# A change to a kernel

A Trainium2 kernel in raw Bass. Each change is traced through the code before it is run; then its result is given, and at the end why.

## The inputs

From the reference program:

~~~python
kernel_name = 'mk_dlrm_tower_d1_rec_r8_f8fbd5'
~~~

The reference program's inputs, by name, type and shape:

~~~text
r_dense_x: float32 [512, 128]
ids: int32 [512, 26]
tbl_0: float32 [1000, 128]
tbl_1: float32 [1250, 128]
tbl_2: float32 [12500, 128]
tbl_3: float32 [125000, 128]
tbl_4: float32 [1250, 128]
tbl_5: float32 [1000, 128]
tbl_6: float32 [1250, 128]
tbl_7: float32 [1250, 128]
tbl_8: float32 [1000, 128]
tbl_9: float32 [12500, 128]
tbl_10: float32 [1250, 128]
tbl_11: float32 [12500, 128]
tbl_12: float32 [1000, 128]
tbl_13: float32 [12500, 128]
tbl_14: float32 [12500, 128]
tbl_15: float32 [1000, 128]
tbl_16: float32 [12500, 128]
tbl_17: float32 [12500, 128]
tbl_18: float32 [12500, 128]
tbl_19: float32 [1000, 128]
tbl_20: float32 [1250, 128]
tbl_21: float32 [1000, 128]
tbl_22: float32 [1250, 128]
tbl_23: float32 [1250, 128]
tbl_24: float32 [1000, 128]
tbl_25: float32 [1250, 128]
W_top1: float32 [479, 512]
b_top1: float32 [512]
W_top2: float32 [512, 256]
b_top2: float32 [256]
W_top3: float32 [256, 1]
~~~

## The kernel

This version passes the check below.

~~~python
from contextlib import ExitStack
import concourse.bass as bass
from concourse import mybir
F32 = mybir.dt.float32
BF16 = mybir.dt.bfloat16
F16 = mybir.dt.float16
I32 = mybir.dt.int32
ALU = mybir.AluOpType
ACT = mybir.ActivationFunctionType
P = 128
B, D = 512, 128
FIELDS = 26
VECS = FIELDS + 1
QUAD = 32
TILES = B // P
PICKED = [0, 5, 8, 12]
SMALL = 1000
ROWS_EACH = 8
SP_ROWS = SMALL // ROWS_EACH
PARTS = 3
GATHERED = [f for f in range(FIELDS) if f not in PICKED]
K = len(PICKED)
ORDER = PICKED + [FIELDS] + GATHERED
EARLY = 16
E_BLOCKS = [list(range(k, min(k + 4, EARLY))) for k in range(K, EARLY, 4)]
L_BLOCKS = [list(range(k, min(k + 4, VECS))) for k in range(EARLY, VECS, 4)]
BLOCKS = E_BLOCKS + L_BLOCKS
NE, NB = len(E_BLOCKS), len(BLOCKS)
FIELD_CUT = ORDER[EARLY]
GROUP = P // QUAD
GROUPS = P // GROUP
HOLDS = QUAD // EARLY
E_STEPS = EARLY // (GROUP * HOLDS)
L_STEPS = (VECS - EARLY + GROUP - 1) // GROUP
STEPS = E_STEPS + L_STEPS
FILL = 16
HALVES = GROUPS // FILL
FILLS = 2 * HALVES
N1, N2 = 512, 256
C1, C2 = N1 // P, N2 // P
def build(nc, x, ids, picked_ids, picked_tables, tables, w1_pairs, w1_dense, b1, w2, b2, w3, out):
    x_v = x.rearrange("(p t) d -> p t d", t=TILES)
    ids_v = ids.rearrange("(p t) f -> p t f", t=TILES)
    with ExitStack() as ctx:
        def sb(name, shape, dt=F32):
            return ctx.enter_context(nc.sbuf_tensor(name, shape, dt))
        def pb(name, shape):
            return ctx.enter_context(nc.psum_tensor(name, shape, F32))
        def sem(name):
            return ctx.enter_context(nc.semaphore(name))
        row_no = sb("row_no", [P, ROWS_EACH])
        ids_all = sb("ids_all", [P, 2, B], I32)
        ids_f = sb("ids_f", [P, 2, B], F16)
        hot = sb("hot", [P, 2, ROWS_EACH, B], BF16)
        tbl = sb("tbl", [P, 2, ROWS_EACH, D])
        rest = sb("rest", [P, 2, ROWS_EACH, D])
        part = sb("part", [P, 2, PARTS, ROWS_EACH, D], BF16)
        found = sb("found", [D, K, B])
        ident = sb("ident", [P, P])
        idx = sb("idx", [P, FIELDS], I32)
        rows = sb("rows", [P, VECS - K, D])
        xt = sb("xt", [D, P, QUAD])
        zt = sb("zt", [P, STEPS, P])
        w1p_sb = sb("w1p_sb", [P, STEPS, N1])
        w1d_sb = sb("w1d_sb", [P, N1])
        w2_sb = sb("w2_sb", [P, C1, N2])
        w3_sb = sb("w3_sb", [P, C2])
        b1_sb = sb("b1_sb", [P, C1])
        b2_sb = sb("b2_sb", [P, C2])
        h1 = sb("h1", [P, C1, P])
        h2 = sb("h2", [P, C2, P])
        y_sb = sb("y_sb", [P, TILES])
        tp = pb("tp", [P, 2, 4, P])
        gram = pb("gram", [P, 2, FILL, 64])
        ps1 = pb("ps1", [P, C1, P])
        ps2 = pb("ps2", [P, 4, P])
        s_sp = sem("sp_cleared")
        s_pool = sem("pool_cleared")
        s_zero = sem("ident_zeroed")
        s_ident = sem("ident_ready")
        s_no = sem("row_no_ready")
        s_pad = sem("pads_zeroed")
        s_ids = [sem(f"picked_ids_in_{i}") for i in range(2)]
        s_tbl = [sem(f"picked_table_in_{i}") for i in range(2)]
        s_idf = sem("ids_converted")
        s_hi = sem("part_0_ready")
        s_rest = sem("rest_ready")
        s_mid = sem("part_1_ready")
        s_lo = sem("part_2_ready")
        s_hot = sem("one_hot_ready")
        s_look = sem("looked_up")
        s_found = sem("found_copied")
        s_idx = [sem("idx_low_in"), sem("idx_high_in")]
        s_dense = sem("dense_in")
        s_rows = [sem(f"rows_in_{k}") for k in range(NB)]
        s_w1 = sem("w1_in")
        s_w2 = sem("w2_in")
        s_tr = [sem(f"transposed_{k}") for k in range(NB)]
        s_xt = sem("xt_blocks_ready")
        s_xp = sem("xt_picked_ready")
        s_gram = sem("gram_ready")
        s_za = sem("z_copied_act")
        s_zv = sem("z_copied_dve")
        s_l1 = sem("layer1_ready")
        s_h1 = sem("h1_ready")
        s_l2 = sem("layer2_ready")
        s_ua = sem("upper_z_copied_act")
        s_uv = sem("upper_z_copied_dve")
        s_h2 = sem("h2_ready")
        s_l3 = sem("layer3_ready")
        s_y = sem("y_ready")
        s_out = sem("out_written")
        block = ctx.enter_context(nc.Block())
        gathers = [16 * sum(ORDER[p] < FIELDS for p in blk) for blk in BLOCKS]
        def z_copies(eng, copy, t, f, samples, upper, done):
            b0 = GROUP * FILL * (f % HALVES)
            early = f < HALVES
            cols = EARLY if early else GROUP * L_STEPS
            steps = slice(0, E_STEPS) if early else slice(E_STEPS, STEPS)
            for half in (1, 0) if early else (0,):
                height = EARLY if early and half == 0 else QUAD
                if early and half == 0:
                    eng.wait_ge(upper, HALVES * t + (f + 1))
                for s in samples:
                    for q in range(GROUP):
                        first = s * cols + GROUP * half + q
                        last = copy(
                            zt[QUAD * q:QUAD * q + height, steps,
                               b0 + s:b0 + GROUP * FILL:GROUP].rearrange("p j g -> p g j"),
                            gram[QUAD * s:QUAD * s + height, f % 2, :,
                                 first:(s + 1) * cols:GROUP * HOLDS if early else GROUP])
                if half == 1:
                    last.then_inc(upper, 1)
            last.then_inc(done, 1)
        @block.sync
        def _(sp):
            def early_loads(t):
                sp.dma_start(idx[:, 0:FIELD_CUT], ids_v[:, bass.ds(t, 1), 0:FIELD_CUT]).then_inc(s_idx[0], 16)
                sp.dma_start(rows[:, 0, :], x_v[:, bass.ds(t, 1), :]).then_inc(s_dense, 16)
            def late_loads(t):
                sp.dma_start(idx[:, FIELD_CUT:], ids_v[:, bass.ds(t, 1), FIELD_CUT:]).then_inc(s_idx[1], 16)
            early_loads(0)
            late_loads(0)
            for k in range(K):
                if k >= 2:
                    sp.wait_ge(s_hot, k - 1)
                sp.dma_start(ids_all[:, k % 2, :],
                             picked_ids[k:k + 1, :].to_broadcast([P, B])).then_inc(s_ids[k % 2], 16)
                if k >= 2:
                    sp.wait_ge(s_rest, k - 1)
                sp.dma_start(tbl[0:SP_ROWS, k % 2],
                             picked_tables[k].rearrange("(p c) d -> p c d", c=ROWS_EACH)).then_inc(s_tbl[k % 2], 16)
            sp.dma_start(w1p_sb[:, :, :], w1_pairs).then_inc(s_w1, 16)
            sp.dma_start(w1d_sb[:, :], w1_dense).then_inc(s_w1, 16)
            sp.dma_start(w2_sb[:, :, :], w2.rearrange("(c p) n -> p c n", p=P)).then_inc(s_w2, 16)
            sp.dma_start(w3_sb[:, :], w3).then_inc(s_w2, 16)
            sp.dma_start(b1_sb[:, :], b1).then_inc(s_w2, 16)
            sp.dma_start(b2_sb[:, :], b2).then_inc(s_w2, 16)
            with sp.Fori(1, TILES) as t:
                for k in range(NE):
                    sp.wait_ge(s_tr[k], t + 1)
                sp.sem_inc(s_sp, 1)
                early_loads(t)
                for k in range(NE, NB):
                    sp.wait_ge(s_tr[k], t + 1)
                sp.sem_inc(s_sp, 1)
                late_loads(t)
            sp.wait_ge(s_y, TILES + 1)
            sp.dma_start(out.rearrange("(p t) o -> p (t o)", t=TILES), y_sb[:, :]).then_inc(s_out, 16)
            sp.wait_ge(s_out, 16)
        @block.gpsimd
        def _(pool):
            pool.iota(row_no[:, :], [[1, ROWS_EACH]], base=0, channel_multiplier=ROWS_EACH,
                      allow_small_or_imprecise_dtypes=True).then_inc(s_no, 1)
            pool.memset(ident[:, :], 0.0).then_inc(s_zero, 1)
            pool.wait_ge(s_zero, 1)
            pool.affine_select(out=ident[:, :], in_=ident[:, :], compare_op=ALU.not_equal, fill=1.0,
                               base=0, pattern=[[-1, P]], channel_multiplier=1).then_inc(s_ident, 1)
            with pool.Fori(0, TILES) as t:
                for k, blk in enumerate(BLOCKS):
                    if k in (0, NE):
                        pool.wait_ge(s_idx[k // NE], 16 * t + 16)
                        for m in (range(NE) if k == 0 else range(NE, NB)):
                            pool.wait_ge(s_tr[m], t + 1)
                        pool.sem_inc(s_pool, 1)
                    for p in blk:
                        f = ORDER[p]
                        if f < FIELDS:
                            pool.indirect_dma_start(
                                rows[:, p - K, :], None, tables[f][:, :],
                                bass.IndirectOffsetOnAxis(ap=idx[:, f:f + 1], axis=0),
                            ).then_inc(s_rows[k], 16)
        @block.scalar
        def _(act):
            def copy(dst, src):
                return act.activation(dst, src, ACT.Copy)
            act.sem_inc(s_za, 1)
            act.sem_inc(s_h1, 1)
            act.sem_inc(s_y, 1)
            for k in range(K):
                i = k % 2
                act.wait_ge(s_ids[i], 16 * (k // 2 + 1))
                copy(ids_f[:, i, :], ids_all[:, i, :]).then_inc(s_idf, 1)
                act.wait_ge(s_tbl[i], 16 * (k // 2 + 1))
                if k >= 2:
                    act.wait_ge(s_look, k - 1)
                copy(part[0:SP_ROWS, i, 0], tbl[0:SP_ROWS, i]).then_inc(s_hi, 1)
                act.wait_ge(s_rest, k + 1)
                copy(part[0:SP_ROWS, i, 1], rest[0:SP_ROWS, i]).then_inc(s_mid, 1)
                if k >= 1:
                    act.wait_ge(s_look, k)
                    copy(found[:, k - 1, :], gram[:, (k - 1) % 2, 0:8, :].rearrange("d a b -> d (a b)")).then_inc(s_found, 1)
            act.wait_ge(s_look, K)
            copy(found[:, K - 1, :], gram[:, (K - 1) % 2, 0:8, :].rearrange("d a b -> d (a b)")).then_inc(s_found, 1)
            act.wait_ge(s_found, K)
            act.wait_ge(s_w2, 64)
            with act.Fori(0, TILES) as t:
                act.wait_ge(s_gram, FILLS * t + 1)
                for half in range(HOLDS):
                    last = copy(xt[:, :, half * EARLY:half * EARLY + K].rearrange("d b k -> d k b"),
                                found[:, :, bass.ds(t * P, P)])
                last.then_inc(s_xp, 1)
                act.wait_ge(s_l1, t + 1)
                for f in range(FILLS):
                    act.wait_ge(s_gram, FILLS * t + (f + 2))
                    z_copies(act, copy, t, f, (0, 1), s_ua, s_za)
                act.wait_ge(s_l1, t + 2)
                for c in range(C1):
                    act.activation(h1[:, c, :], ps1[:, c, :], ACT.Relu, bias=b1_sb[:, c:c + 1]).then_inc(s_h1, 1)
                act.wait_ge(s_l2, t + 1)
                for c in range(C2):
                    act.activation(h2[:, c, :], ps2[:, c, :], ACT.Relu, bias=b2_sb[:, c:c + 1]).then_inc(s_h2, 1)
                act.wait_ge(s_l3, t + 1)
                copy(y_sb[:, bass.ds(t, 1)], ps2[:, C2, 0:1]).then_inc(s_y, 1)
        @block.vector
        def _(dve):
            dve.sem_inc(s_xt, 1)
            dve.sem_inc(s_zv, 1)
            dve.memset(xt[:, :, VECS:VECS + 1], 0.0).then_inc(s_pad, 1)
            dve.wait_ge(s_no, 1)
            for k in range(K):
                i = k % 2
                dve.wait_ge(s_idf, k + 1)
                if k >= 2:
                    dve.wait_ge(s_look, k - 1)
                for c in range(ROWS_EACH):
                    last = dve.tensor_scalar(hot[0:SP_ROWS, i, c, :], ids_f[0:SP_ROWS, i, :],
                                             row_no[0:SP_ROWS, c:c + 1], None, ALU.is_equal)
                last.then_inc(s_hot, 1)
                dve.wait_ge(s_hi, k + 1)
                dve.tensor_tensor(rest[0:SP_ROWS, i], tbl[0:SP_ROWS, i], part[0:SP_ROWS, i, 0],
                                  ALU.subtract).then_inc(s_rest, 1)
                dve.wait_ge(s_mid, k + 1)
                dve.tensor_tensor(part[0:SP_ROWS, i, 2], rest[0:SP_ROWS, i], part[0:SP_ROWS, i, 1],
                                  ALU.subtract).then_inc(s_lo, 1)
            with dve.Fori(0, TILES) as t:
                def xt_block(k):
                    dve.wait_ge(s_tr[k], t + 2)
                    blk = BLOCKS[k]
                    src = tp[:, k % 2, 0:len(blk), :].rearrange("d f b -> d b f")
                    if k < NE:
                        dst = xt[:, :, :].rearrange("d b (r v) -> d b r v", r=HOLDS)[:, :, :, blk[0]:blk[-1] + 1]
                        src = src.unsqueeze(2).broadcast_to([D, P, HOLDS, len(blk)])
                    else:
                        dst = xt[:, :, blk[0]:blk[-1] + 1]
                    dve.tensor_copy(dst, src).then_inc(s_xt, 1)
                def z_fill(f):
                    dve.wait_ge(s_gram, FILLS * t + (f + 2))
                    z_copies(dve, dve.tensor_copy, t, f, (2, 3), s_uv, s_zv)
                dve.wait_ge(s_gram, FILLS * t + 1)
                for k in range(NE):
                    xt_block(k)
                dve.wait_ge(s_l1, t + 1)
                for f in range(HALVES):
                    z_fill(f)
                for k in range(NE, NB):
                    xt_block(k)
                for f in range(HALVES, FILLS):
                    z_fill(f)
        @block.tensor
        def _(pe):
            for k in range(NB):
                pe.sem_inc(s_tr[k], 1)
            pe.sem_inc(s_gram, 1)
            pe.sem_inc(s_l1, 1)
            for k in range(K):
                i = k % 2
                pe.wait_ge(s_hot, k + 1)
                if k >= 2:
                    pe.wait_ge(s_found, k - 1)
                for n, ready in enumerate((s_hi, s_mid, s_lo)):
                    pe.wait_ge(ready, k + 1)
                    for c in range(ROWS_EACH):
                        last = pe.matmul(gram[:, i, 0:8, :].rearrange("d a b -> d (a b)"),
                                         part[0:SP_ROWS, i, n, c, :], hot[0:SP_ROWS, i, c, :],
                                         start=n == 0 and c == 0, stop=n == PARTS - 1 and c == ROWS_EACH - 1)
                last.then_inc(s_look, 1)
            pe.wait_ge(s_ident, 1)
            pe.wait_ge(s_found, K)
            pe.wait_ge(s_pad, 1)
            pe.wait_ge(s_w1, 32)
            pe.wait_ge(s_w2, 64)
            with pe.Fori(0, TILES) as t:
                def transposes(k):
                    if k == 0:
                        pe.wait_ge(s_dense, 16 * t + 16)
                    pe.wait_ge(s_rows[k], gathers[k] * t + gathers[k])
                    pe.wait_ge(s_xt, NB * t + (1 if k < 2 else k))
                    for i, p in enumerate(BLOCKS[k]):
                        last = pe.transpose(tp[:, k % 2, i, :], rows[:, p - K, :], ident[:, :])
                    last.then_inc(s_tr[k], 1)
                def products(f):
                    prev = FILLS * t + (1 if f < 2 else f)
                    pe.wait_ge(s_za, prev)
                    pe.wait_ge(s_zv, prev)
                    v0, v1 = (0, EARLY) if f < HALVES else (EARLY, EARLY + GROUP * L_STEPS)
                    for g in range(FILL):
                        b0 = ((f % HALVES) * FILL + g) * GROUP
                        last = pe.matmul(
                            gram[:, f % 2, g, 0:GROUP * (v1 - v0)].rearrange("p (s v) -> p s v", s=GROUP),
                            xt[:, b0:b0 + GROUP, :].rearrange("d s v -> d (s v)"),
                            xt[:, b0:b0 + GROUP, v0:v1], start=True, stop=True)
                    last.then_inc(s_gram, 1)
                def layer1(steps, first):
                    for c in range(C1):
                        if first:
                            pe.matmul(ps1[:, c, :], w1d_sb[:, c * P:(c + 1) * P], xt[:, :, K],
                                      start=c == 0, stop=False, skip_group_check=True)
                        for j in steps:
                            last = pe.matmul(ps1[:, c, :], w1p_sb[:, j, c * P:(c + 1) * P], zt[:, j, :],
                                             start=False, stop=j == STEPS - 1, skip_group_check=True)
                    return last
                for k in range(NE):
                    transposes(k)
                pe.wait_ge(s_xt, NB * t + (NE + 1))
                pe.wait_ge(s_xp, t + 1)
                for f in range(HALVES):
                    products(f)
                for k in range(NE, NB):
                    transposes(k)
                pe.wait_ge(s_h1, C1 * t + 1)
                pe.wait_ge(s_za, FILLS * t + (HALVES + 1))
                pe.wait_ge(s_zv, FILLS * t + (HALVES + 1))
                layer1(range(E_STEPS), True)
                pe.wait_ge(s_xt, NB * t + (NB + 1))
                for f in range(HALVES, FILLS):
                    products(f)
                pe.wait_ge(s_za, FILLS * t + (FILLS + 1))
                pe.wait_ge(s_zv, FILLS * t + (FILLS + 1))
                layer1(range(E_STEPS, STEPS), False).then_inc(s_l1, 1)
                pe.wait_ge(s_h1, C1 * t + (C1 + 1))
                pe.wait_ge(s_y, t + 1)
                for c in range(C2):
                    for j in range(C1):
                        last = pe.matmul(ps2[:, c, :], w2_sb[:, j, c * P:(c + 1) * P], h1[:, j, :],
                                         start=j == 0, stop=j == C1 - 1)
                last.then_inc(s_l2, 1)
                pe.wait_ge(s_h2, C2 * t + C2)
                for c in range(C2):
                    last = pe.matmul(ps2[:, C2, 0:1], h2[:, c, :], w3_sb[:, c:c + 1], start=c == 0, stop=c == C2 - 1)
                last.then_inc(s_l3, 1)
def pair_rows():
    row = {}
    for i in range(VECS):
        for j in range(i + 1, VECS):
            row[i, j] = len(row)
    nothing = VECS * (VECS - 1) // 2 + D
    out = [[nothing] * STEPS for _ in range(P)]
    for q in range(GROUP):
        for r in range(QUAD):
            for j in range(STEPS):
                if j < E_STEPS:
                    a, b = r % EARLY, GROUP * (HOLDS * j + r // EARLY) + q
                else:
                    a, b = r, EARLY + GROUP * (j - E_STEPS) + q
                if a < b < VECS:
                    out[QUAD * q + r][j] = row[min(ORDER[a], ORDER[b]), max(ORDER[a], ORDER[b])]
    return out
def kernel(**inputs):
    import numpy as np
    import concourse.bacc as bacc
    from concourse.bass_utils import run_bass_kernel_spmd as run
    nc = bacc.Bacc("TRN2", target_bir_lowering=False, num_devices=1)
    arrays = {}
    def give(name, a):
        arrays[name] = np.ascontiguousarray(a)
        return nc.dram_tensor(name, a.shape, mybir.dt.from_np(arrays[name].dtype), kind="ExternalInput").ap()
    w1 = np.asarray(inputs["W_top1"])
    padded = np.concatenate([w1, np.zeros((1, N1), w1.dtype)])
    ids = np.asarray(inputs["ids"])
    args = [
        give("x", inputs["r_dense_x"]), give("ids", ids),
        give("picked_ids", ids.reshape(P, TILES, FIELDS)[:, :, PICKED].transpose(2, 1, 0).reshape(K, B)),
        give("picked_tables", np.stack([np.asarray(inputs[f"tbl_{f}"]) for f in PICKED])),
        {f: give(f"tbl_{f}", inputs[f"tbl_{f}"]) for f in GATHERED},
        give("w1_pairs", padded[np.array(pair_rows())]),
        give("w1_dense", w1[-D:]),
        give("b1", np.asarray(inputs["b_top1"]).reshape(C1, P).T),
        give("w2", inputs["W_top2"]),
        give("b2", np.asarray(inputs["b_top2"]).reshape(C2, P).T),
        give("w3", np.asarray(inputs["W_top3"]).reshape(C2, P).T),
    ]
    out = nc.dram_tensor("y", (B, 1), F32, kind="ExternalOutput").ap()
    build(nc, *args, out)
    return run(nc, [arrays], core_ids=[0]).results[0]["y"]
~~~

## The check

Each version is built for the chip and then run in the instruction-level simulator with its race detector on. The run must end, and the outputs must be finite and agree with the reference within bounds. A version can fail by a data race, a semaphore race, a deadlock, NaN or inf, wrong values, a read of memory that it has not written, or a refusal by the build. The simulator fills memory that was never written with NaN and refuses most reads of bytes that still belong to an earlier tile. The race detector takes semaphore waits and drains, with what follows from them, as order. Queue order serves between TensorE's matmuls and transposes, except in the row-tile case below; on another engine it does not order a compute instruction's write after an earlier compute instruction's read, whatever the distance. It also counts as data races, when nothing orders them, two engines on one PSUM bank and 32-partition quadrant, reads included; two matmuls from different row tiles of one tiling mode into one bank and quadrant; and two Pool instructions in which different Q7 cores both read or both write the same 16 partitions, the cores being counted from each operand's start partition. A wait on an engine's compute instruction covers its earlier compute instructions. Most reads of SBUF or PSUM bytes last written under another tensor's name are refused, padding included.

## Change 1, to the kernel above

~~~diff
--- before.py
+++ after.py
@@ -21,25 +21,22 @@
 GATHERED = [f for f in range(FIELDS) if f not in PICKED]
 K = len(PICKED)
 ORDER = PICKED + [FIELDS] + GATHERED
-EARLY = 16
-E_BLOCKS = [list(range(k, min(k + 4, EARLY))) for k in range(K, EARLY, 4)]
-L_BLOCKS = [list(range(k, min(k + 4, VECS))) for k in range(EARLY, VECS, 4)]
-BLOCKS = E_BLOCKS + L_BLOCKS
-NE, NB = len(E_BLOCKS), len(BLOCKS)
-FIELD_CUT = ORDER[EARLY]
+AHEAD = K + 1
+BLOCKS = [list(range(k, min(k + 4, VECS))) for k in range(AHEAD, VECS, 4)]
+NB = len(BLOCKS)
+LOW = NB // 2
+FIELD_CUT = ORDER[BLOCKS[LOW][0]]
 GROUP = P // QUAD
 GROUPS = P // GROUP
-HOLDS = QUAD // EARLY
-E_STEPS = EARLY // (GROUP * HOLDS)
-L_STEPS = (VECS - EARLY + GROUP - 1) // GROUP
-STEPS = E_STEPS + L_STEPS
-FILL = 16
-HALVES = GROUPS // FILL
-FILLS = 2 * HALVES
+STEPS = (VECS + GROUP - 1) // GROUP
+COLS = STEPS * GROUP
+SPARE = QUAD - VECS
+XROWS = GROUP * SPARE * STEPS
+FILL = 8
+FILLS = GROUPS // FILL
 N1, N2 = 512, 256
 C1, C2 = N1 // P, N2 // P
-def build(nc, x, ids, picked_ids, picked_tables, tables, w1_pairs, w1_dense, b1, w2, b2, w3, out):
-    x_v = x.rearrange("(p t) d -> p t d", t=TILES)
+def build(nc, x_t, ids, picked_ids, picked_tables, tables, w1, b1, w2, b2, w3, out):
     ids_v = ids.rearrange("(p t) f -> p t f", t=TILES)
     with ExitStack() as ctx:
         def sb(name, shape, dt=F32):
@@ -55,14 +52,13 @@
         tbl = sb("tbl", [P, 2, ROWS_EACH, D])
         rest = sb("rest", [P, 2, ROWS_EACH, D])
         part = sb("part", [P, 2, PARTS, ROWS_EACH, D], BF16)
-        found = sb("found", [D, K, B])
+        found = sb("found", [D, AHEAD, B])
         ident = sb("ident", [P, P])
         idx = sb("idx", [P, FIELDS], I32)
-        rows = sb("rows", [P, VECS - K, D])
+        rows = sb("rows", [P, VECS - AHEAD, D])
         xt = sb("xt", [D, P, QUAD])
         zt = sb("zt", [P, STEPS, P])
-        w1p_sb = sb("w1p_sb", [P, STEPS, N1])
-        w1d_sb = sb("w1d_sb", [P, N1])
+        w1_sb = sb("w1_sb", [P, STEPS, N1])
         w2_sb = sb("w2_sb", [P, C1, N2])
         w3_sb = sb("w3_sb", [P, C2])
         b1_sb = sb("b1_sb", [P, C1])
@@ -71,7 +67,7 @@
         h2 = sb("h2", [P, C2, P])
         y_sb = sb("y_sb", [P, TILES])
         tp = pb("tp", [P, 2, 4, P])
-        gram = pb("gram", [P, 2, FILL, 64])
+        gram = pb("gram", [P, 2, FILL, P])
         ps1 = pb("ps1", [P, C1, P])
         ps2 = pb("ps2", [P, 4, P])
         s_sp = sem("sp_cleared")
@@ -92,6 +88,7 @@
         s_found = sem("found_copied")
         s_idx = [sem("idx_low_in"), sem("idx_high_in")]
         s_dense = sem("dense_in")
+        s_spare = sem("spare_rows_in")
         s_rows = [sem(f"rows_in_{k}") for k in range(NB)]
         s_w1 = sem("w1_in")
         s_w2 = sem("w2_in")
@@ -104,43 +101,34 @@
         s_l1 = sem("layer1_ready")
         s_h1 = sem("h1_ready")
         s_l2 = sem("layer2_ready")
-        s_ua = sem("upper_z_copied_act")
-        s_uv = sem("upper_z_copied_dve")
         s_h2 = sem("h2_ready")
         s_l3 = sem("layer3_ready")
         s_y = sem("y_ready")
         s_out = sem("out_written")
         block = ctx.enter_context(nc.Block())
-        gathers = [16 * sum(ORDER[p] < FIELDS for p in blk) for blk in BLOCKS]
-        def z_copies(eng, copy, t, f, samples, upper, done):
-            b0 = GROUP * FILL * (f % HALVES)
-            early = f < HALVES
-            cols = EARLY if early else GROUP * L_STEPS
-            steps = slice(0, E_STEPS) if early else slice(E_STEPS, STEPS)
-            for half in (1, 0) if early else (0,):
-                height = EARLY if early and half == 0 else QUAD
-                if early and half == 0:
-                    eng.wait_ge(upper, HALVES * t + (f + 1))
-                for s in samples:
-                    for q in range(GROUP):
-                        first = s * cols + GROUP * half + q
-                        last = copy(
-                            zt[QUAD * q:QUAD * q + height, steps,
-                               b0 + s:b0 + GROUP * FILL:GROUP].rearrange("p j g -> p g j"),
-                            gram[QUAD * s:QUAD * s + height, f % 2, :,
-                                 first:(s + 1) * cols:GROUP * HOLDS if early else GROUP])
-                if half == 1:
-                    last.then_inc(upper, 1)
+        gathers = [16 * len(blk) for blk in BLOCKS]
+        def z_copies(copy, f, samples, done):
+            b0 = GROUP * FILL * f
+            for s in samples:
+                for q in range(GROUP):
+                    last = copy(
+                        zt[QUAD * q:QUAD * q + VECS, :, b0 + s:b0 + GROUP * FILL:GROUP].rearrange("p j g -> p g j"),
+                        gram[QUAD * s:QUAD * s + VECS, f % 2, :, s * COLS + q:(s + 1) * COLS:GROUP])
             last.then_inc(done, 1)
         @block.sync
         def _(sp):
-            def early_loads(t):
+            def low_ids(t):
                 sp.dma_start(idx[:, 0:FIELD_CUT], ids_v[:, bass.ds(t, 1), 0:FIELD_CUT]).then_inc(s_idx[0], 16)
-                sp.dma_start(rows[:, 0, :], x_v[:, bass.ds(t, 1), :]).then_inc(s_dense, 16)
-            def late_loads(t):
+            def high_ids(t):
                 sp.dma_start(idx[:, FIELD_CUT:], ids_v[:, bass.ds(t, 1), FIELD_CUT:]).then_inc(s_idx[1], 16)
-            early_loads(0)
-            late_loads(0)
+            def spare_rows(t):
+                for q in range(GROUP):
+                    n = SPARE * STEPS
+                    sp.dma_start(zt[QUAD * q + VECS:QUAD * (q + 1), :, :],
+                                 x_t[n * q:n * (q + 1), bass.ds(t, 1), :].rearrange("(i j) t b -> i (j t) b", j=STEPS)
+                                 ).then_inc(s_spare, 16)
+            low_ids(0)
+            high_ids(0)
             for k in range(K):
                 if k >= 2:
                     sp.wait_ge(s_hot, k - 1)
@@ -150,21 +138,25 @@
                     sp.wait_ge(s_rest, k - 1)
                 sp.dma_start(tbl[0:SP_ROWS, k % 2],
                              picked_tables[k].rearrange("(p c) d -> p c d", c=ROWS_EACH)).then_inc(s_tbl[k % 2], 16)
-            sp.dma_start(w1p_sb[:, :, :], w1_pairs).then_inc(s_w1, 16)
-            sp.dma_start(w1d_sb[:, :], w1_dense).then_inc(s_w1, 16)
+            sp.dma_start(found[:, K, :], x_t[0:D].rearrange("d t b -> d (t b)")).then_inc(s_dense, 16)
+            sp.dma_start(w1_sb[:, :, :], w1).then_inc(s_w1, 16)
+            spare_rows(0)
             sp.dma_start(w2_sb[:, :, :], w2.rearrange("(c p) n -> p c n", p=P)).then_inc(s_w2, 16)
             sp.dma_start(w3_sb[:, :], w3).then_inc(s_w2, 16)
             sp.dma_start(b1_sb[:, :], b1).then_inc(s_w2, 16)
             sp.dma_start(b2_sb[:, :], b2).then_inc(s_w2, 16)
             with sp.Fori(1, TILES) as t:
-                for k in range(NE):
+                for k in range(LOW):
                     sp.wait_ge(s_tr[k], t + 1)
                 sp.sem_inc(s_sp, 1)
-                early_loads(t)
-                for k in range(NE, NB):
+                low_ids(t)
+                for k in range(LOW, NB):
                     sp.wait_ge(s_tr[k], t + 1)
                 sp.sem_inc(s_sp, 1)
-                late_loads(t)
+                high_ids(t)
+                sp.wait_ge(s_l1, t)
+                sp.sem_inc(s_sp, 1)
+                spare_rows(t)
             sp.wait_ge(s_y, TILES + 1)
             sp.dma_start(out.rearrange("(p t) o -> p (t o)", t=TILES), y_sb[:, :]).then_inc(s_out, 16)
             sp.wait_ge(s_out, 16)
@@ -178,25 +170,21 @@
                                base=0, pattern=[[-1, P]], channel_multiplier=1).then_inc(s_ident, 1)
             with pool.Fori(0, TILES) as t:
                 for k, blk in enumerate(BLOCKS):
-                    if k in (0, NE):
-                        pool.wait_ge(s_idx[k // NE], 16 * t + 16)
-                        for m in (range(NE) if k == 0 else range(NE, NB)):
+                    if k in (0, LOW):
+                        pool.wait_ge(s_idx[k // LOW], 16 * t + 16)
+                        for m in (range(LOW) if k == 0 else range(LOW, NB)):
                             pool.wait_ge(s_tr[m], t + 1)
                         pool.sem_inc(s_pool, 1)
                     for p in blk:
                         f = ORDER[p]
-                        if f < FIELDS:
-                            pool.indirect_dma_start(
-                                rows[:, p - K, :], None, tables[f][:, :],
-                                bass.IndirectOffsetOnAxis(ap=idx[:, f:f + 1], axis=0),
-                            ).then_inc(s_rows[k], 16)
+                        pool.indirect_dma_start(
+                            rows[:, p - AHEAD, :], None, tables[f][:, :],
+                            bass.IndirectOffsetOnAxis(ap=idx[:, f:f + 1], axis=0),
+                        ).then_inc(s_rows[k], 16)
         @block.scalar
         def _(act):
             def copy(dst, src):
                 return act.activation(dst, src, ACT.Copy)
-            act.sem_inc(s_za, 1)
-            act.sem_inc(s_h1, 1)
-            act.sem_inc(s_y, 1)
             for k in range(K):
                 i = k % 2
                 act.wait_ge(s_ids[i], 16 * (k // 2 + 1))
@@ -209,34 +197,44 @@
                 copy(part[0:SP_ROWS, i, 1], rest[0:SP_ROWS, i]).then_inc(s_mid, 1)
                 if k >= 1:
                     act.wait_ge(s_look, k)
-                    copy(found[:, k - 1, :], gram[:, (k - 1) % 2, 0:8, :].rearrange("d a b -> d (a b)")).then_inc(s_found, 1)
+                    copy(found[:, k - 1, :], gram[:, (k - 1) % 2, 0:4, :].rearrange("d a b -> d (a b)")).then_inc(s_found, 1)
             act.wait_ge(s_look, K)
-            copy(found[:, K - 1, :], gram[:, (K - 1) % 2, 0:8, :].rearrange("d a b -> d (a b)")).then_inc(s_found, 1)
+            copy(found[:, K - 1, :], gram[:, (K - 1) % 2, 0:4, :].rearrange("d a b -> d (a b)")).then_inc(s_found, 1)
             act.wait_ge(s_found, K)
+            act.wait_ge(s_dense, 16)
             act.wait_ge(s_w2, 64)
-            with act.Fori(0, TILES) as t:
-                act.wait_ge(s_gram, FILLS * t + 1)
-                for half in range(HOLDS):
-                    last = copy(xt[:, :, half * EARLY:half * EARLY + K].rearrange("d b k -> d k b"),
-                                found[:, :, bass.ds(t * P, P)])
-                last.then_inc(s_xp, 1)
+            def hidden2(t):
+                act.wait_ge(s_l2, t)
+                for c in range(C2):
+                    act.activation(h2[:, c, :], ps2[:, c, :], ACT.Relu, bias=b2_sb[:, c:c + 1]).then_inc(s_h2, 1)
+            def result(t):
+                act.wait_ge(s_l3, t)
+                copy(y_sb[:, bass.ds(t - 1, 1)], ps2[:, C2, 0:1]).then_inc(s_y, 1)
+            def tile(t, follows):
+                if follows:
+                    act.wait_ge(s_gram, FILLS * t)
+                copy(xt[:, :, 0:AHEAD].rearrange("d b k -> d k b"),
+                     found[:, :, bass.ds(t * P, P)]).then_inc(s_xp, 1)
+                if follows:
+                    act.wait_ge(s_l1, t)
+                for f in range(FILLS):
+                    act.wait_ge(s_gram, FILLS * t + (f + 1))
+                    z_copies(copy, f, (0, 1), s_za)
+                if follows:
+                    hidden2(t)
                 act.wait_ge(s_l1, t + 1)
-                for f in range(FILLS):
-                    act.wait_ge(s_gram, FILLS * t + (f + 2))
-                    z_copies(act, copy, t, f, (0, 1), s_ua, s_za)
-                act.wait_ge(s_l1, t + 2)
                 for c in range(C1):
                     act.activation(h1[:, c, :], ps1[:, c, :], ACT.Relu, bias=b1_sb[:, c:c + 1]).then_inc(s_h1, 1)
-                act.wait_ge(s_l2, t + 1)
-                for c in range(C2):
-                    act.activation(h2[:, c, :], ps2[:, c, :], ACT.Relu, bias=b2_sb[:, c:c + 1]).then_inc(s_h2, 1)
-                act.wait_ge(s_l3, t + 1)
-                copy(y_sb[:, bass.ds(t, 1)], ps2[:, C2, 0:1]).then_inc(s_y, 1)
+                if follows:
+                    result(t)
+            tile(0, False)
+            with act.Fori(1, TILES) as t:
+                tile(t, True)
+            hidden2(TILES)
+            result(TILES)
         @block.vector
         def _(dve):
-            dve.sem_inc(s_xt, 1)
-            dve.sem_inc(s_zv, 1)
-            dve.memset(xt[:, :, VECS:VECS + 1], 0.0).then_inc(s_pad, 1)
+            dve.memset(xt[:, :, VECS:QUAD], 0.0).then_inc(s_pad, 1)
             dve.wait_ge(s_no, 1)
             for k in range(K):
                 i = k % 2
@@ -253,36 +251,25 @@
                 dve.wait_ge(s_mid, k + 1)
                 dve.tensor_tensor(part[0:SP_ROWS, i, 2], rest[0:SP_ROWS, i], part[0:SP_ROWS, i, 1],
                                   ALU.subtract).then_inc(s_lo, 1)
-            with dve.Fori(0, TILES) as t:
-                def xt_block(k):
+            def tile(t, follows):
+                if follows:
+                    dve.wait_ge(s_gram, FILLS * t)
+                for k, blk in enumerate(BLOCKS):
                     dve.wait_ge(s_tr[k], t + 2)
-                    blk = BLOCKS[k]
-                    src = tp[:, k % 2, 0:len(blk), :].rearrange("d f b -> d b f")
-                    if k < NE:
-                        dst = xt[:, :, :].rearrange("d b (r v) -> d b r v", r=HOLDS)[:, :, :, blk[0]:blk[-1] + 1]
-                        src = src.unsqueeze(2).broadcast_to([D, P, HOLDS, len(blk)])
-                    else:
-                        dst = xt[:, :, blk[0]:blk[-1] + 1]
-                    dve.tensor_copy(dst, src).then_inc(s_xt, 1)
-                def z_fill(f):
-                    dve.wait_ge(s_gram, FILLS * t + (f + 2))
-                    z_copies(dve, dve.tensor_copy, t, f, (2, 3), s_uv, s_zv)
-                dve.wait_ge(s_gram, FILLS * t + 1)
-                for k in range(NE):
-                    xt_block(k)
-                dve.wait_ge(s_l1, t + 1)
-                for f in range(HALVES):
-                    z_fill(f)
-                for k in range(NE, NB):
-                    xt_block(k)
-                for f in range(HALVES, FILLS):
-                    z_fill(f)
+                    dve.tensor_copy(xt[:, :, blk[0]:blk[-1] + 1],
+                                    tp[:, k % 2, 0:len(blk), :].rearrange("d f b -> d b f")).then_inc(s_xt, 1)
+                if follows:
+                    dve.wait_ge(s_l1, t)
+                for f in range(FILLS):
+                    dve.wait_ge(s_gram, FILLS * t + (f + 1))
+                    z_copies(dve.tensor_copy, f, (2, 3), s_zv)
+            tile(0, False)
+            with dve.Fori(1, TILES) as t:
+                tile(t, True)
         @block.tensor
         def _(pe):
             for k in range(NB):
                 pe.sem_inc(s_tr[k], 1)
-            pe.sem_inc(s_gram, 1)
-            pe.sem_inc(s_l1, 1)
             for k in range(K):
                 i = k % 2
                 pe.wait_ge(s_hot, k + 1)
@@ -291,90 +278,95 @@
                 for n, ready in enumerate((s_hi, s_mid, s_lo)):
                     pe.wait_ge(ready, k + 1)
                     for c in range(ROWS_EACH):
-                        last = pe.matmul(gram[:, i, 0:8, :].rearrange("d a b -> d (a b)"),
+                        last = pe.matmul(gram[:, i, 0:4, :].rearrange("d a b -> d (a b)"),
                                          part[0:SP_ROWS, i, n, c, :], hot[0:SP_ROWS, i, c, :],
                                          start=n == 0 and c == 0, stop=n == PARTS - 1 and c == ROWS_EACH - 1)
                 last.then_inc(s_look, 1)
             pe.wait_ge(s_ident, 1)
             pe.wait_ge(s_found, K)
             pe.wait_ge(s_pad, 1)
-            pe.wait_ge(s_w1, 32)
+            pe.wait_ge(s_w1, 16)
             pe.wait_ge(s_w2, 64)
-            with pe.Fori(0, TILES) as t:
-                def transposes(k):
-                    if k == 0:
-                        pe.wait_ge(s_dense, 16 * t + 16)
-                    pe.wait_ge(s_rows[k], gathers[k] * t + gathers[k])
-                    pe.wait_ge(s_xt, NB * t + (1 if k < 2 else k))
-                    for i, p in enumerate(BLOCKS[k]):
-                        last = pe.transpose(tp[:, k % 2, i, :], rows[:, p - K, :], ident[:, :])
-                    last.then_inc(s_tr[k], 1)
-                def products(f):
-                    prev = FILLS * t + (1 if f < 2 else f)
-                    pe.wait_ge(s_za, prev)
-                    pe.wait_ge(s_zv, prev)
-                    v0, v1 = (0, EARLY) if f < HALVES else (EARLY, EARLY + GROUP * L_STEPS)
-                    for g in range(FILL):
-                        b0 = ((f % HALVES) * FILL + g) * GROUP
-                        last = pe.matmul(
-                            gram[:, f % 2, g, 0:GROUP * (v1 - v0)].rearrange("p (s v) -> p s v", s=GROUP),
-                            xt[:, b0:b0 + GROUP, :].rearrange("d s v -> d (s v)"),
-                            xt[:, b0:b0 + GROUP, v0:v1], start=True, stop=True)
-                    last.then_inc(s_gram, 1)
-                def layer1(steps, first):
-                    for c in range(C1):
-                        if first:
-                            pe.matmul(ps1[:, c, :], w1d_sb[:, c * P:(c + 1) * P], xt[:, :, K],
-                                      start=c == 0, stop=False, skip_group_check=True)
-                        for j in steps:
-                            last = pe.matmul(ps1[:, c, :], w1p_sb[:, j, c * P:(c + 1) * P], zt[:, j, :],
-                                             start=False, stop=j == STEPS - 1, skip_group_check=True)
-                    return last
-                for k in range(NE):
-                    transposes(k)
-                pe.wait_ge(s_xt, NB * t + (NE + 1))
-                pe.wait_ge(s_xp, t + 1)
-                for f in range(HALVES):
-                    products(f)
-                for k in range(NE, NB):
-                    transposes(k)
-                pe.wait_ge(s_h1, C1 * t + 1)
-                pe.wait_ge(s_za, FILLS * t + (HALVES + 1))
-                pe.wait_ge(s_zv, FILLS * t + (HALVES + 1))
-                layer1(range(E_STEPS), True)
-                pe.wait_ge(s_xt, NB * t + (NB + 1))
-                for f in range(HALVES, FILLS):
-                    products(f)
-                pe.wait_ge(s_za, FILLS * t + (FILLS + 1))
-                pe.wait_ge(s_zv, FILLS * t + (FILLS + 1))
-                layer1(range(E_STEPS, STEPS), False).then_inc(s_l1, 1)
-                pe.wait_ge(s_h1, C1 * t + (C1 + 1))
-                pe.wait_ge(s_y, t + 1)
+            def transposes(t, k, follows):
+                pe.wait_ge(s_rows[k], gathers[k] * t + gathers[k])
+                if k >= 2:
+                    pe.wait_ge(s_xt, NB * t + (k - 1))
+                elif follows:
+                    pe.wait_ge(s_xt, NB * t)
+                for i, p in enumerate(BLOCKS[k]):
+                    last = pe.transpose(tp[:, k % 2, i, :], rows[:, p - AHEAD, :], ident[:, :])
+                last.then_inc(s_tr[k], 1)
+            def products(t, f, follows):
+                if f >= 2 or follows:
+                    for done in (s_za, s_zv):
+                        pe.wait_ge(done, FILLS * t + (f - 1) if f >= 2 else FILLS * t)
+                for g in range(FILL):
+                    b0 = (f * FILL + g) * GROUP
+                    last = pe.matmul(
+                        gram[:, f % 2, g, 0:GROUP * COLS].rearrange("p (s v) -> p s v", s=GROUP),
+                        xt[:, b0:b0 + GROUP, :].rearrange("d s v -> d (s v)"),
+                        xt[:, b0:b0 + GROUP, 0:COLS], start=True, stop=True)
+                last.then_inc(s_gram, 1)
+            def layer1(t, follows):
+                pe.wait_ge(s_spare, 16 * GROUP * t + 16 * GROUP)
+                for done in (s_za, s_zv):
+                    pe.wait_ge(done, FILLS * t + FILLS)
+                if follows:
+                    pe.wait_ge(s_h1, C1 * t)
+                for c in range(C1):
+                    for j in range(STEPS):
+                        last = pe.matmul(ps1[:, c, :], w1_sb[:, j, c * P:(c + 1) * P], zt[:, j, :],
+                                         start=j == 0, stop=j == STEPS - 1)
+                last.then_inc(s_l1, 1)
+            def layer2(t, follows):
+                pe.wait_ge(s_h1, C1 * t)
+                if follows:
+                    pe.wait_ge(s_y, t - 1)
                 for c in range(C2):
                     for j in range(C1):
                         last = pe.matmul(ps2[:, c, :], w2_sb[:, j, c * P:(c + 1) * P], h1[:, j, :],
                                          start=j == 0, stop=j == C1 - 1)
                 last.then_inc(s_l2, 1)
-                pe.wait_ge(s_h2, C2 * t + C2)
+            def layer3(t):
+                pe.wait_ge(s_h2, C2 * t)
                 for c in range(C2):
-                    last = pe.matmul(ps2[:, C2, 0:1], h2[:, c, :], w3_sb[:, c:c + 1], start=c == 0, stop=c == C2 - 1)
+                    last = pe.matmul(ps2[:, C2, 0:1], h2[:, c, :], w3_sb[:, c:c + 1],
+                                     start=c == 0, stop=c == C2 - 1)
                 last.then_inc(s_l3, 1)
+            def tile(t, follows, layers):
+                for k in range(NB):
+                    transposes(t, k, follows)
+                pe.wait_ge(s_xt, NB * t + NB)
+                pe.wait_ge(s_xp, t + 1)
+                for f in range(FILLS):
+                    products(t, f, follows)
+                if follows:
+                    layer2(t, layers)
+                layer1(t, follows)
+                if follows:
+                    layer3(t)
+            tile(0, False, False)
+            tile(1, True, False)
+            with pe.Fori(2, TILES) as t:
+                tile(t, True, True)
+            layer2(TILES, True)
+            layer3(TILES)
 def pair_rows():
     row = {}
     for i in range(VECS):
         for j in range(i + 1, VECS):
             row[i, j] = len(row)
-    nothing = VECS * (VECS - 1) // 2 + D
+    pairs = len(row)
+    nothing = pairs + D
     out = [[nothing] * STEPS for _ in range(P)]
     for q in range(GROUP):
         for r in range(QUAD):
             for j in range(STEPS):
-                if j < E_STEPS:
-                    a, b = r % EARLY, GROUP * (HOLDS * j + r // EARLY) + q
-                else:
-                    a, b = r, EARLY + GROUP * (j - E_STEPS) + q
-                if a < b < VECS:
-                    out[QUAD * q + r][j] = row[min(ORDER[a], ORDER[b]), max(ORDER[a], ORDER[b])]
+                b = GROUP * j + q
+                if r >= VECS:
+                    out[QUAD * q + r][j] = pairs + min((q * SPARE + r - VECS) * STEPS + j, D)
+                elif r < b < VECS:
+                    out[QUAD * q + r][j] = row[min(ORDER[r], ORDER[b]), max(ORDER[r], ORDER[b])]
     return out
 def kernel(**inputs):
     import numpy as np
@@ -387,14 +379,14 @@
         return nc.dram_tensor(name, a.shape, mybir.dt.from_np(arrays[name].dtype), kind="ExternalInput").ap()
     w1 = np.asarray(inputs["W_top1"])
     padded = np.concatenate([w1, np.zeros((1, N1), w1.dtype)])
-    ids = np.asarray(inputs["ids"])
+    ids, x = np.asarray(inputs["ids"]), np.asarray(inputs["r_dense_x"])
     args = [
-        give("x", inputs["r_dense_x"]), give("ids", ids),
+        give("x_t", np.concatenate([x, np.zeros((B, XROWS - D), x.dtype)], 1).reshape(P, TILES, XROWS).transpose(2, 1, 0)),
+        give("ids", ids),
         give("picked_ids", ids.reshape(P, TILES, FIELDS)[:, :, PICKED].transpose(2, 1, 0).reshape(K, B)),
         give("picked_tables", np.stack([np.asarray(inputs[f"tbl_{f}"]) for f in PICKED])),
         {f: give(f"tbl_{f}", inputs[f"tbl_{f}"]) for f in GATHERED},
-        give("w1_pairs", padded[np.array(pair_rows())]),
-        give("w1_dense", w1[-D:]),
+        give("w1", padded[np.array(pair_rows())]),
         give("b1", np.asarray(inputs["b_top1"]).reshape(C1, P).T),
         give("w2", inputs["W_top2"]),
         give("b2", np.asarray(inputs["b_top2"]).reshape(C2, P).T),
~~~

### Trace

1. Diff, in order.
- Constants: the early/late split goes. AHEAD=5 and BLOCKS covers positions 5..26 in fours, so NB=6 and LOW=3. STEPS=7, COLS=28, SPARE=5, XROWS=140, FILL=8, FILLS=4.
- Buffers: `found` gains a slot, `rows` has 22 slots, `w1_sb` replaces two weight tiles, `gram` becomes [P,2,8,128].
- Semaphores: `s_spare` added, `s_ua` and `s_uv` removed.
- `z_copies` is rewritten: 27 rows, 7 steps.
- SP: `low_ids`, `high_ids`, `spare_rows`; dense x goes to `found[:, K, :]`.
- Pool: splits at LOW, gathers every block position.
- ACT: three initial `sem_inc` lines removed (`s_za`, `s_h1`, `s_y`); the loop is shifted with `hidden2` and `result`.
- DVE: initial `s_xt` and `s_zv` increments removed; memset widened to 27..31.
- PE: initial `s_gram` and `s_l1` increments removed; layers 2 and 3 run one tile late.
- Host: `pair_rows` with spare rows, `x_t`, one `w1`.

2. Space and banks. `tp` is 4 KiB, two banks; `gram` is 8 KiB, four banks; `ps1` and `ps2` take one each: eight. SBUF grows by about 4.5 KiB to about 115 KiB per partition. Both fit.

3. Id split. ORDER[17] is GATHERED[12], which is 16, so FIELD_CUT=16. Blocks 0..2 use positions 5..16, fields 1..15, all in the low load. Blocks 3..5 use 16..25. `s_idx[k // LOW]` picks 0 at k=0 and 1 at k=3. Consistent.

4. Lookup. `gram[:, i, 0:4, :]` is 512 columns, one bank, as before. Slot i=1 starts two banks later. PE waits `s_found` K before the products reuse it.

5. Are all bytes of `xt` written before the products? Columns 0..4 come from ACT (`s_xp`), 5..26 from DVE (`s_xt` NB*t+NB), 27..31 from the memset (`s_pad`). ACT reads `found[:, K]` after `act.wait_ge(s_dense, 16)`. All are covered. Overwriting for tile t waits `s_gram` at 4t, all products of tile t-1.

6. Products and copies. For fill f and group g, b0=32f+4g; the output has 112 columns in a 128-column slot, so none crosses a bank. The copy source s*28+q to (s+1)*28 step 4 has seven entries, g has eight; the destination columns 32f+s step 4 have eight. Shapes agree as [27,8,7]. ACT reads quadrants 0 and 1, DVE quadrants 2 and 3. The Trainium skill states that different quadrants of one bank do not collide, so these concurrent reads are allowed. At f=2, t=0 PE waits `s_za` and `s_zv` at 1, which is fill 0 copied. At t=1, f=0 it waits 4. These counts fit the removed seeds.

7. Transposes. k=2, t=0 waits `s_xt` 1, block 0 copied; k=5 waits 4, block 3 copied; at t=1, k=0 waits 6. `s_tr` keeps its seed, and DVE waits t+2. Consistent.

8. `zt` spare rows. Four DMAs fill partitions 32q+27..32q+31 over all seven steps; PE waits 64t+64, the full sum of the four. The rewrite for tile t waits `sp.wait_ge(s_l1, t)`, which is layer1 of tile t-1. ACT and DVE wait the same before rewriting rows 0..26. No unwritten row reaches layer1. The x rows number 20 partitions by 7 steps = 140, with rows past 127 zero and mapped to the zero weight row.

9. Shifted layers. Does anything cycle? PE tile 0 does transposes, products and layer1 (`s_l1`=1). ACT tile 0 copies z, then writes h1 (`s_h1`=4). PE tile 1: products, `layer2(1)` waits `s_h1` 4, `s_l2`=1; `layer1(1)`; `layer3(1)` waits `s_h2` 2. ACT tile 1: z copies, `hidden2(1)` after `s_l2` 1, `s_h2`=2, then h1 after `s_l1` 2, then `result(1)` after `s_l3` 1, so `s_y`=1. PE tile 2: `layer2(2)` waits `s_y` 1. Tile 3 waits `s_y` 2; the tail `layer2(4)` waits `s_y` 3, which ACT's `result(3)` gives. The tail `hidden2(4)` and `result(4)` bring `s_y` to 4. The loops advance.

10. Reuse in those layers. h1 is overwritten after `s_l1` t+1, whose matmul follows `layer2(t)` on PE, and `s_l2` was awaited too. `hidden2(t)` overwrites h2 after `result(t-1)` awaited `s_l3`. The `ps2` rewrite by `layer2` waits for `result` through `s_y`. `ps1` is rewritten after `s_h1` 4t. Each is ordered.

11. Each removed seed needs its waits re-based. `s_za`, `s_zv`, `s_xt`, `s_gram`, `s_l1`, `s_h1`: all waits printed in the new text count from zero, as run above. `s_y`: PE's waits are t-1, re-based. What of SP? The closing lines remain context in the diff: `sp.wait_ge(s_y, TILES + 1)`, and then the output DMA. With the seed `act.sem_inc(s_y, 1)` present the total was 1+4=5. That line is deleted. The remaining increments are only `copy(y_sb[:, bass.ds(t - 1, 1)], ps2[:, C2, 0:1]).then_inc(s_y, 1)`, run for t=1,2,3 and TILES: four.

12. Is there another increment of `s_y` in the printed code? PE only waits on it; DVE and Pool do not name it. So the value stops at 4, SP waits for 5, and the output DMA is never issued. The other engines finish and SP waits for ever.

13. Remaining places. ps1 groups run one c at a time, each closed before the next `start`, so the bank-wide clearing of bits, which the Trainium skill describes, leaves finished sums intact. The `x_t` view keeps t as a size-one dim, and its destination has five partitions from dim 0. In `pair_rows`, r<b gives each pair once, and b=27 gives the zero row.

14. Weighing. No race or unwritten read was found on the way, and the arithmetic is consistent. The stuck wait on `s_y` holds on every schedule: 4 increments against `TILES + 1` = 5. The forecast is a hang at SP's last wait, before the output is written.

Verdict before the run: it deadlocks (chance of passing: 3 in 100).

### Result

The version deadlocked.

~~~text
DeadlockException: Deadlock detected!
simulate(): machine quiescent with 5 timeline(s) still parked — deadlock:
  The program has branches, so an instruction said to be still to come may never run.
  Core 0: SP is stuck at I-126 (DMACopy, kernel.py:161): y_ready (Sem146) is 4 and must be >= 5. Everything found on this core that adds to it has run; ACT I-390 (Activation, kernel.py:187) is the last in program order.
  Core 0: PL is stuck at I-1103 (EventSemaphore): barrier_Pool_Activation_PE_DVE_SP_gather (Sem96) is 3 and must be >= 4. SP I-1100 (Drain, just after kernel.py:161) would add 1, but comes 2 instructions after I-126, where SP is stuck.
  Core 0: PE is stuck at I-1097 (EventSemaphore, just after kernel.py:333): barrier_Pool_Activation_PE_DVE_SP_release (Sem97) is 0 and must be >= 1. PL I-1104 (EventSemaphore) would add 4, but comes 1 instruction after I-1103, where PL is stuck.
  Core 0: DVE is stuck at I-1099 (EventSemaphore): barrier_Pool_Activation_PE_DVE_SP_release (Sem97) is 0 and must be >= 1. PL I-1104 (EventSemaphore) would add 4, but comes 1 instruction after I-1103, where PL is stuck.
  Core 0: ACT is stuck at I-1095 (EventSemaphore, just after kernel.py:187): barrier_Pool_Activation_PE_DVE_SP_release (Sem97) is 0 and must be >= 1. PL I-1104 (EventSemaphore) would add 4, but comes 1 instruction after I-1103, where PL is stuck.
~~~

## Trying a fix

Step 11 of the trace, with step 12, found this fault: SP's I-126 needs `y_ready` at 5 and it is 4. ACT I-390 is its last increment. Deleting `act.sem_inc(s_y, 1)` set it off; the wait must count the four real results.

~~~diff
--- before.py
+++ after.py
@@ -158,5 +158,5 @@
                 sp.sem_inc(s_sp, 1)
                 spare_rows(t)
-            sp.wait_ge(s_y, TILES + 1)
+            sp.wait_ge(s_y, TILES)
             sp.dma_start(out.rearrange("(p t) o -> p (t o)", t=TILES), y_sb[:, :]).then_inc(s_out, 16)
             sp.wait_ge(s_out, 16)
~~~

Four `result` copies raise `s_y` to 4, so SP passes only after the last column of `y_sb` is written, and the output DMA can issue. PE's waits on `s_y` already count from zero and stay right. No space or other count changes. The other engines had reached the closing barrier, so a second deadlock is unlikely. What remains is wrong values or a race that the hang hid; recounting found neither. Chance of passing: 93 in 100.

The patched version passed the check.

The run confirms that the hang is gone and that the check passes, though the patched version was not run on a chip. The patch cures the fault: SP's wait still covers the fourth `y_sb` write, so no needed order is lost. It is a single line, it adds no order beyond the output DMA's own need, and it gives up no part of the change. Putting the seed back would also end the hang, but each PE wait for `s_y` at `t - 1` would then count one result too few, so the tail `layer2(4)` could write other columns of the `ps2` bank before `result(3)` has read its column, with nothing ordering the two engines on that bank.

## Why change 1 failed

The deciding rule is arithmetic from the code: a wait above the sum of all the increments that remain never ends. Before the change the seed in `act.sem_inc(s_y, 1)` supplied the extra 1 in `TILES + 1`. A chip would hang too: the Trainium skill's page on debugging hangs lists an unsatisfiable set of semaphore waits as a cause. The failing version was not run on a chip.

The trace in hindsight. The trace's forecast was right; steps 11 and 12 decided it.

Step 12 is false where it says "The other engines finish": five timelines are parked, with Pool at the barrier gather and PE, DVE and ACT at its release. Only their kernel work is done.

Step 2's "about 115 KiB" is too high: the printed tiles sum to 114,872 bytes, about 112 KiB; the growth of 4.5 KiB is right.

Two phrases are loose. Step 13's slice keeps t at size one, but the rearrange then folds it into `(j t)`. Step 14's "SP's last wait" is the last but one in the code, since `sp.wait_ge(s_out, 16)` follows the output DMA.

The patched version's pass settles, for the simulator and its check, the points on `xt` coverage, quadrant sharing, `zt` spare rows and the shifted layers in steps 5 to 10.

To carry over. When a change removes an increment of a semaphore, a seed for instance, list every wait on that semaphore on every engine, unchanged lines included, and compare each threshold with the remaining increments that can run before that wait passes.
